# A change to a kernel

A Trainium2 kernel in raw Bass. Each change is traced through the code before it is run; then its result is given, and at the end why.

## The inputs

From the reference program:

~~~python
kernel_name = 'mk_seq_preln_d1_jaxref_r4_3d0f44'
_drawn_inputs = setup_inputs
def setup_inputs(seed: int=0):
    np.random.seed(seed)
    _w = jnp.asarray
    def _L0_attn_setup():
        import jax, jax.numpy as jnp
        import numpy as np
        HIDDEN = 1024
        NUM_HEADS = 32
        HEAD_DIM = HIDDEN // NUM_HEADS
        def _fp8_roundtrip(x):
            return x.astype(jnp.float8_e4m3fn).astype(jnp.float32)
        key = jax.random.key(seed)
        ks = jax.random.split(key, 10)
        B, S = (2, 1024)
        hidden_states = jax.random.normal(ks[0], (B, S, HIDDEN), dtype=jnp.float32)
        scale = 0.02
        def lin(kw, kb):
            w = jax.random.normal(kw, (HIDDEN, HIDDEN), dtype=jnp.float32) * scale
            b = jax.random.normal(kb, (HIDDEN,), dtype=jnp.float32) * scale
            return (w, b)
        wq, bq = lin(ks[1], ks[2])
        wk, bk = lin(ks[3], ks[4])
        wv, bv = lin(ks[5], ks[6])
        wl, bl = lin(ks[7], ks[8])
        wq, bq = (_fp8_roundtrip(wq), _fp8_roundtrip(bq))
        wk, bk = (_fp8_roundtrip(wk), _fp8_roundtrip(bk))
        wv, bv = (_fp8_roundtrip(wv), _fp8_roundtrip(bv))
        return {'hidden_states': hidden_states, 'wq': wq, 'bq': bq, 'wk': wk, 'bk': bk, 'wv': wv, 'bv': bv, 'wl': wl, 'bl': bl}
    _L0_attn_in = _L0_attn_setup()
    def _L0_ffn_setup():
        import jax, jax.numpy as jnp
        import numpy as np
        B, S, D_IN, D_OUT = (2, 512, 1024, 1024)
        E, K, R = (8, 2, 16)
        SCALING = 32.0 / 16.0
        key = jax.random.key(seed)
        ks = jax.random.split(key, 6)
        x = jax.random.normal(ks[0], (B, S, D_IN), dtype=jnp.float32)
        gate_w = jax.random.normal(ks[1], (E, D_IN), dtype=jnp.float32) * 0.02
        base_w = jax.random.normal(ks[2], (D_OUT, D_IN), dtype=jnp.float32) * 0.02
        base_b = jax.random.normal(ks[3], (D_OUT,), dtype=jnp.float32) * 0.02
        lora_A = jax.random.normal(ks[4], (E, R, D_IN), dtype=jnp.float32) * 0.02
        lora_B = jax.random.normal(ks[5], (E, D_OUT, R), dtype=jnp.float32) * 0.02
        return {'x': x, 'gate_w': gate_w, 'base_w': base_w, 'base_b': base_b, 'lora_A': lora_A, 'lora_B': lora_B}
    _L0_ffn_in = _L0_ffn_setup()
    _d = {'L0_attn_hidden_states': _L0_attn_in['hidden_states'], 'L0_attn_wq': _L0_attn_in['wq'], 'L0_attn_bq': _L0_attn_in['bq'], 'L0_attn_wk': _L0_attn_in['wk'], 'L0_attn_bk': _L0_attn_in['bk'], 'L0_attn_wv': _L0_attn_in['wv'], 'L0_attn_bv': _L0_attn_in['bv'], 'L0_attn_wl': _L0_attn_in['wl'], 'L0_attn_bl': _L0_attn_in['bl'], 'L0_ffn_gate_w': _L0_ffn_in['gate_w'], 'L0_ffn_base_w': _L0_ffn_in['base_w'], 'L0_ffn_base_b': _L0_ffn_in['base_b'], 'L0_ffn_lora_A': _L0_ffn_in['lora_A'], 'L0_ffn_lora_B': _L0_ffn_in['lora_B']}
    _x0 = _d['L0_attn_hidden_states']
    _d['L0_attn_hidden_states'] = jax.random.normal(jax.random.fold_in(jax.random.key(seed), 1), (2, 2048, 1024), dtype=_x0.dtype)
    del _x0
    return _d
def setup_inputs(seed=0):
    import zlib
    import numpy as np
    out = dict(_drawn_inputs(seed))
    spreads = {}
    factors = {'L0_attn_bq': 31.796, 'L0_attn_bk': 25.72, 'L0_attn_bv': 8.0, 'L0_ffn_base_b': 3.589}
    for name, (base, spread) in spreads.items():
        noise = np.random.default_rng([zlib.crc32(name.encode()), seed]).standard_normal(out[name].shape)
        drawn = base * np.exp(spread * noise) if base else spread * noise
        out[name] = jnp.asarray(drawn.astype(out[name].dtype))
    for name, factor in factors.items():
        out[name] = (out[name] * factor).astype(out[name].dtype)
    return out
~~~

## The kernel

This version passes the check below. Parts that the changes do not touch are left out, as marked.

~~~python
from contextlib import ExitStack
import concourse.bass as bass
from concourse import mybir
P = 128
QD = 32
NQ = P // QD
HID = 1024
HEADS = 32
HD = HID // HEADS
assert HD == QD and HEADS == QD
KC = HID // P
HALF = 512
NB = HID // HALF
EXPERTS = 8
RANK = 16
ER = EXPERTS * RANK
AG = ER + EXPERTS
LORA_SCALING = 32.0 / 16.0
LN_EPS = 1e-5
X_SCALE_EXP = 8
W_SCALE_EXP = 14
A_SCALE_EXP = 14
SCORE_SCALE = 1.0 / float(HD) ** 0.5
ALU = mybir.AluOpType
ACT = mybir.ActivationFunctionType
AX = mybir.AxisListType
F32 = mybir.dt.float32
F16 = mybir.dt.float16
I32 = mybir.dt.int32
U32 = mybir.dt.uint32
RMAX = bass.bass_isa.ReduceOp.max
GROUPS = ("k", "q", "v", "base")
MATRICES = ("ag", "q", "k", "v", "base")
AG_, A_, B_, V_, BASE_ = range(len(MATRICES))
def block_kernel(nc, x, wT, agT, lora_b, biases, out):
    T = x.shape[0] // P
    with ExitStack() as ctx:
        def sb(name, shape, dt=F32):
            return ctx.enter_context(nc.sbuf_tensor(name, shape, dt))
        def ps(name, shape, dt=F32):
            return ctx.enter_context(nc.psum_tensor(name, shape, dt))
        def sem(name):
            return ctx.enter_context(nc.semaphore(name))
        w_hi = {g: sb(f"w_hi_{g}", [P, KC, HID], F16) for g in ("k", "q")}
        w_lo = {g: sb(f"w_lo_{g}", [P, KC, HID], F16) for g in ("k", "q")}
        v_parts = sb("v_parts", [P, 2, KC, HID], F16)
        base_parts = sb("base_parts", [P, KC, 2, HID], F16)
        w_hi["v"], w_lo["v"] = v_parts[:, 0, :, :], v_parts[:, 1, :, :]
        w_hi["base"], w_lo["base"] = base_parts[:, :, 0, :], base_parts[:, :, 1, :]
# ... lines 50 to 81 left out
        NG = len(MATRICES)
# ... lines 83 to 99 left out
        acc_to_a = sb("acc_to_a", [P, 3])
        block_diag_len = QD * P
        work = sb("work", [P, block_diag_len + 10 * HID])
        at = [0]
        def carve(n):
            at[0] += n
            return work[:, at[0] - n:at[0]]
        stage = work[:, 0:KC * HID].rearrange("p (k n) -> p k n", k=KC)
        diag = carve(block_diag_len).bitcast(F16).rearrange("p (t a c) -> p t a c", t=QD, a=2)
        soft = carve(HID)
        res = carve(HID)
        x1 = carve(HID)
        y = carve(HID)
        assert at[0] == KC * HID
        ld = carve(HID)
        xn = carve(HID)
        ev = carve(HID)
        moving_parts = carve(HID).bitcast(F16).rearrange("p (t a c) -> p t a c", t=QD, a=2)
        turned = carve(HID)
        spread_parts = carve(HID).bitcast(F16).rearrange("p (t a c) -> p t a c", t=QD, a=2)
        ag_stage = work[:, at[0] - 3 * HID:at[0] - 3 * HID + KC * AG].rearrange("p (k n) -> p k n", k=KC)
        assert KC * AG <= 2 * HID
        q_stage = v_parts[:, :, :, :].rearrange("p a k n -> p (a k n)").bitcast(F32).rearrange(
            "p (k n) -> p k n", k=KC)
        base_slots = base_parts[:, :, :, :].rearrange("p k a n -> p (k a n)").bitcast(F32).rearrange(
            "p (k n) -> p k n", k=KC)
        HK = KC // 2
        SHIFT = 3
        staged = {MATRICES[A_]: [stage[:, k, :] for k in range(KC)],
                  "ag": [ag_stage[:, k, :] for k in range(KC)],
                  MATRICES[B_]: [q_stage[:, k, :] for k in range(KC)],
                  "v": [stage[:, k, :] for k in range(KC)],
                  "base": [base_slots[:, SHIFT + k, :] if k < KC - SHIFT else stage[:, k, :] for k in range(KC)]}
        order = {g: [*range(KC)] if g in ("ag", "base") else [*range(HK, KC), *range(HK)] for g in MATRICES}
        lo_flag_int = sb("lo_flag_int", [P, 1], I32)
        x_hi = sb("x_hi", [P, KC, P], F16)
# ... lines 136 to 138 left out
        row_hi = sb("row_hi", [P, HID], F16)
# ... lines 140 to 155 left out
        attn_ps = ps("attn_ps", [P, HID])
# ... lines 157 to 178 left out
        diag_zero = sem("diag_zero")
# ... lines 180 to 188 left out
        row_summed = sem("row_summed")
# ... lines 190 to 196 left out
        row1_lo = sem("row1_lo")
        xhi_ready = sem("xhi_ready")
        xlo_ready = sem("xlo_ready")
# ... lines 200 to 208 left out
        a_hi_ready = sem("a_hi_ready")
        b_hi_ready = sem("b_hi_ready")
        v_hi_ready = sem("v_hi_ready")
        p_hi_ready = sem("p_hi_ready")
        a_lo_ready = sem("a_lo_ready")
# ... lines 214 to 216 left out
        adiag_ready = sem("adiag_ready")
        vdiag_ready = sem("vdiag_ready")
# ... lines 219 to 226 left out
        ctx_acc = sem("ctx_acc")
        ctx_turned = sem("ctx_turned")
# ... lines 229 to 235 left out
        row2_lo = sem("row2_lo")
        x2hi_ready = sem("x2hi_ready")
# ... lines 238 to 251 left out
        lowt_ready = sem("lowt_ready")
        base_acc = sem("base_acc")
        base_free = sem("base_free")
        block = ctx.enter_context(nc.Block())
        FIRST, SECOND = MATRICES[A_], MATRICES[B_]
        turned3 = turned.rearrange("p (t c) -> p t c", t=QD)
        A_ACT, A_DVE = (0, 1), (2, 3)
        V_ACT, V_DVE = (0, 1, 2), (3,)
        def spread_quadrant(copy, g, ready):
            s = slice(g * QD, (g + 1) * QD)
            copy(diag[s, :, :, s], spread_parts[s, :, :, :]).then_inc(ready, 1)
        A_STEPS = 9
        act_hi = {"ag": 6, "k": 6, "q": 6, "v": KC, "base": KC}
        act_before = {g: sum(act_hi[m] for m in MATRICES[:j]) for j, g in enumerate(MATRICES)}
        n_split = NG * KC
        def rows(ap, t):
            return ap[bass.ds(t * P, P), :]
        def pipeline(eng, step, tail):
            step(0, prev=False, nxt=True)
            with eng.Fori(1, T - 1) as t:
                step(t, prev=True, nxt=True)
            step(T - 1, prev=True, nxt=False)
            tail(T)
        @block.sync
        def _(sp):
            sp.dma_start(ld, rows(x, 0)).then_inc(ld_loaded, 16)
            def turn1_hi(t):
                sp.wait_ge(row1_hi, t + 1)
                sp.dma_start_transpose(x_hi[:, :, :], row_hi[:, :]).then_inc(xhi_ready, 16)
            def turn1_lo(t):
                sp.wait_ge(row1_lo, t + 1)
                sp.dma_start_transpose(x_lo[:, :, :], row_lo[:, :]).then_inc(xlo_ready, 16)
            def turn2_hi(p):
                sp.wait_ge(row2_hi, p + 1)
                sp.dma_start_transpose(x2_hi[:, :, :], row_hi[:, :]).then_inc(x2hi_ready, 16)
            def turn2_lo(p):
                sp.wait_ge(row2_lo, p + 1)
                sp.dma_start_transpose(x2_lo[:, :, :], row_lo[:, :]).then_inc(x2lo_ready, 16)
            def load(g):
                src = wT[GROUPS.index(g)]
                for k in order[g]:
                    if g == "v":
                        sp.wait_ge(w_lo_done, A_ * KC + order[FIRST].index(k) + 1)
                    elif g == "base" and k >= KC - SHIFT:
                        sp.wait_ge(w_lo_done, V_ * KC + order["v"].index(k) + 1)
                    sp.dma_start(staged[g][k], src[k * P:(k + 1) * P, :]).then_inc(w_loaded[g][k], 16)
            sp.dma_start(ag_stage, agT.rearrange("(k p) n -> p k n", p=P)).then_inc(ag_loaded, 16)
            load(FIRST)
            turn1_hi(0)
            turn1_lo(0)
            load(SECOND)
            for g in MATRICES[1:]:
                b = GROUPS.index(g)
                sp.dma_start(bias[g][:, :], biases[b:b + 1, :].to_broadcast([P, HID])).then_inc(const_loaded, 16)
            sp.dma_start(lora_up[:, :], lora_b).then_inc(const_loaded, 16)
            sp.wait_ge(xn_ready0, 1)
            sp.dma_start(ld, rows(x, 1)).then_inc(ld_loaded, 16)
            load("v")
            load("base")
            def step(t, prev, nxt):
                if prev:
                    sp.wait_ge(x1_ready, t)
                    sp.dma_start(res, rows(x, t)).then_inc(res_loaded, 16)
                    turn2_hi(t - 1)
                if prev:
                    turn2_lo(t - 1)
                if t + 2 < T:
                    sp.wait_ge(centred, t + 1)
                    sp.dma_start(ld, rows(x, t + 2)).then_inc(ld_loaded, 16)
                if nxt:
                    sp.wait_ge(v_acc, 2 * t + 2)
                    turn1_hi(t + 1)
                    turn1_lo(t + 1)
                if prev:
                    sp.wait_ge(base_free, 2 * t + 2)
                    sp.dma_start(rows(out, t - 1), y).then_inc(y_stored, 16)
                else:
                    sp.wait_ge(w_lo_done, n_split)
                    sp.dma_start(res, rows(x, 0)).then_inc(res_loaded, 16)
            step(0, prev=False, nxt=True)
            for t in range(1, T - 1):
# ... lines 333 to 335 left out
            turn2_lo(T - 1)
            sp.wait_ge(base_free, 2 * T + 2)
            sp.dma_start(rows(out, T - 1), y).then_inc(y_stored, 16)
            sp.wait_ge(y_stored, 16 * (T + 1))
        @block.gpsimd
        def _(pool):
            nc.gpsimd.memset(ident[:, :], 0.0).then_inc(ident_zero, 1)
            pool.wait_ge(ident_zero, 1)
            nc.gpsimd.affine_select(out=ident[:, :], in_=ident[:, :], compare_op=ALU.not_equal, fill=1.0, base=0,
                                    pattern=[[-1, P]], channel_multiplier=1).then_inc(consts_set, 1)
            for e in range(EXPERTS):
                nc.gpsimd.memset(expert_no[:, e:e + 1], float(e)).then_inc(consts_set, 1)
            nc.gpsimd.memset(eps_sum[:, :], HID * LN_EPS).then_inc(consts_set, 1)
            nc.gpsimd.memset(pow_half[:, :], -0.5).then_inc(consts_set, 1)
            nc.gpsimd.memset(x_scale[:, :], 2.0 ** X_SCALE_EXP * float(HID) ** 0.5).then_inc(consts_set, 1)
            pool.wait_ge(consts_set, EXPERTS + 4)
            def row_root(t):
                pool.wait_ge(squared, t)
                nc.gpsimd.tensor_tensor(var1[:, :], square_sum[:, :], eps_sum[:, :], ALU.add).then_inc(var_ready1, 1)
                pool.wait_ge(var_ready1, t)
                nc.gpsimd.tensor_tensor(root1[:, :], var1[:, :], pow_half[:, :], ALU.pow).then_inc(root_ready1, 1)
                pool.wait_ge(root_ready1, t)
                nc.gpsimd.tensor_tensor(rstd1[:, :], root1[:, :], x_scale[:, :], ALU.mult).then_inc(rstd_ready1, 1)
            def root(t, var_done, rstd_done):
                pool.wait_ge(var_done, t + 1)
                nc.gpsimd.tensor_tensor(rstd2[:, :], var2[:, :], pow_half[:, :], ALU.pow).then_inc(rstd_done, 1)
            def second_lo(t):
                pool.wait_ge(b_hi_ready, t + 1)
                nc.gpsimd.tensor_tensor(moving_parts[:, :, 1, :], turned3, moving_parts[:, :, 0, :],
                                        ALU.subtract).then_inc(b_lo_ready, 1)
            def v_low(t):
                pool.wait_ge(v_hi_ready, t + 1)
                nc.gpsimd.tensor_tensor(spread_parts[:, :, 1, :], turned3, spread_parts[:, :, 0, :],
                                        ALU.subtract).then_inc(v_lo_ready, 1)
            def base_bias(p):
                pool.wait_ge(xn2_ready, p + 1)
                nc.gpsimd.tensor_tensor(x1, x1, bias["base"][:, :], ALU.add).then_inc(x1_biased, 1)
            def matrix_max(j):
                pool.wait_ge(max_part, j + 1)
                nc.gpsimd.partition_all_reduce(w_max[:, j:j + 1], w_part_max[:, j:j + 1], P, RMAX).then_inc(max_all, 1)
            root(0, var_ready0, rstd_ready0)
            for j in range(BASE_):
                matrix_max(j)
            pool.drain()
            pool.wait_ge(w_lo_done, BASE_ * KC)
            nc.gpsimd.memset(work[:, 0:block_diag_len], 0.0).then_inc(diag_zero, 1)
            pool.wait_ge(const_loaded, 16 * (len(GROUPS) + 1))
            def step(t, prev, nxt):
                if prev:
                    root(t - 1, var_ready2, rstd_ready2)
                if nxt:
                    row_root(t + 1)
                second_lo(t)
                v_low(t)
                if prev:
                    base_bias(t - 1)
                else:
                    pool.wait_ge(lo_flagged, 1)
                    nc.gpsimd.partition_all_reduce(lo_flag_all[:, :], lo_flag[:, :], P, RMAX).then_inc(lo_reduced, 1)
                    matrix_max(BASE_)
            def tail(t):
                root(t - 1, var_ready2, rstd_ready2)
                base_bias(t - 1)
            pipeline(pool, step, tail)
        @block.scalar
        def _(act):
            magnitudes = [part[:, :, :].rearrange("p k n -> p (k n)") for part in (x2_hi, x2_lo)]
            def sums(g):
                j = MATRICES.index(g)
                for i, k in enumerate(order[g]):
                    if g == "ag":
                        act.wait_ge(ag_loaded, 16)
                    else:
                        act.wait_ge(w_loaded[g][k], 16)
                    n = j * KC + i
                    if n >= 2:
                        act.wait_ge(sum_chunk, n - 1)
                    nc.scalar.activation(magnitudes[n % 2][:, 0:staged[g][k].shape[-1]], staged[g][k], ACT.Abs,
                                         accum_out=w_chunk_sum[:, j, k:k + 1]).then_inc(sum_chunk, 1)
            def high_parts(g, hi):
                j = MATRICES.index(g)
                act.wait_ge(scale_ready, j + 1)
                for k in order[g][:act_hi[g]]:
                    if g == "base" and k >= SHIFT:
                        act.wait_ge(w_lo_done, BASE_ * KC + k - SHIFT + 1)
                    nc.scalar.activation(hi[:, k, :], staged[g][k], ACT.Copy,
                                         scale=w_scale[:, j:j + 1]).then_inc(w_hi_act, 1)
            act.wait_ge(xn_ready0, 1)
            nc.scalar.copy(row_hi[:, :], xn).then_inc(row1_hi, 1)
            sums("ag")
            sums(FIRST)
# ... lines 427 to 430 left out
            sums("v")
            act.wait_ge(const_loaded, 16 * (len(GROUPS) + 1))
            for i in range(3):
                nc.scalar.activation(ev, biases_sb[:, i, :], ACT.Abs,
# ... lines 435 to 441 left out
            def row2_high(p, turned_before):
                act.wait_ge(xn2_ready, p + 1)
                act.wait_ge(xhi_ready, turned_before)
                nc.scalar.copy(row_hi[:, :], xn).then_inc(row2_hi, 1)
            def centre(t, prev):
                act.wait_ge(ld_loaded, 16 * (t + 1))
                if prev:
                    act.wait_ge(x2hi_ready, 16 * (t - 1))
                else:
                    act.wait_ge(xhi_ready, 16)
                nc.scalar.activation(row_hi[:, :], ld, ACT.Copy, accum_out=row_sum[:, :]).then_inc(row_summed, 1)
                act.wait_ge(row_summed, t)
                nc.scalar.mul(neg_mean[:, :], row_sum[:, :], -1.0 / HID).then_inc(mean_ready, 1)
                act.wait_ge(mean_ready, t)
                if prev:
                    act.wait_ge(row2_lo, t - 1)
                else:
                    act.wait_ge(row1_lo, 1)
                nc.scalar.activation(xn, ld, ACT.Identity, bias=neg_mean[:, 0:1]).then_inc(centred, 1)
                act.wait_ge(centred, t)
                nc.scalar.activation(row_hi[:, :], xn, ACT.Square, accum_out=square_sum[:, :]).then_inc(squared, 1)
            def row1_high(t):
                act.wait_ge(rstd_ready1, t)
                nc.scalar.activation(row_hi[:, :], xn, ACT.Copy, scale=rstd1[:, 0:1]).then_inc(row1_hi, 1)
            def gate_exp(p):
                act.wait_ge(gap_ready, p + 1)
                nc.scalar.activation(e2[:, :], gap[:, :], ACT.Exp).then_inc(e2_ready, 1)
            def low_copy(p):
                act.wait_ge(low_turned, p + 1)
                nc.scalar.copy(low[:, :], low_ps[:, 2 * P:3 * P]).then_inc(lowt_ready, 1)
            def step(t, prev, nxt):
                if prev:
                    row2_high(t - 1, 16 * (t + 1))
                act.wait_ge(at_ready, t + 1)
                if prev:
                    act.wait_ge(vdiag_ready, NQ * t)
                nc.scalar.copy(spread_parts[:, :, 0, :], turned3).then_inc(a_hi_ready, 1)
                if not prev:
                    act.wait_ge(diag_zero, 1)
                else:
                    act.wait_ge(ctx_acc, t)
                act.wait_ge(a_lo_ready, t + 1)
                for g in A_ACT:
                    spread_quadrant(nc.scalar.copy, g, adiag_ready)
                if nxt:
                    centre(t + 1, prev)
                act.wait_ge(bt_ready, t + 1)
                nc.scalar.copy(moving_parts[:, :, 0, :], turned3).then_inc(b_hi_ready, 1)
                if nxt:
                    row1_high(t + 1)
                if not prev:
                    sums("base")
                act.wait_ge(vt_ready, t + 1)
                act.wait_ge(adiag_ready, NQ * (t + 1))
                nc.scalar.copy(spread_parts[:, :, 0, :], turned3).then_inc(v_hi_ready, 1)
                if prev:
                    gate_exp(t - 1)
                act.wait_ge(shifted, t + 1)
                nc.scalar.activation(soft, soft, ACT.Exp, scale=score_undo[:, 0:1]).then_inc(exped, 1)
                act.wait_ge(v_lo_ready, t + 1)
                act.wait_ge(scored, t + 1)
                spread_quadrant(nc.scalar.copy, V_ACT[0], vdiag_ready)
                if prev:
                    low_copy(t - 1)
                act.wait_ge(pt_ready, t + 1)
                nc.scalar.copy(moving_parts[:, :, 0, :], turned3).then_inc(p_hi_ready, 1)
                for g in V_ACT[1:]:
                    spread_quadrant(nc.scalar.copy, g, vdiag_ready)
                if not prev:
                    high_parts("base", w_hi["base"])
            def tail(t):
                row2_high(t - 1, 16 * t)
                gate_exp(t - 1)
                low_copy(t - 1)
            pipeline(act, step, tail)
        @block.vector
        def _(dve):
# ... lines 519 to 555 left out
            def lora_scaling():
                nc.vector.tensor_tensor(lora_scale0[:, :], w_undo[:, AG_:AG_ + 1], w_scale[:, BASE_:BASE_ + 1],
                                        ALU.mult).then_inc(lora_scaled, 1)
                dve.wait_ge(lora_scaled, 1)
                nc.vector.tensor_scalar(lora_scale[:, :], lora_scale0[:, :], 2.0 ** X_SCALE_EXP * LORA_SCALING,
                                        None, ALU.mult).then_inc(lora_scaled, 1)
                dve.wait_ge(lora_scaled, 2)
            def flag_low_parts():
                dve.wait_ge(lo_squared, 1)
                nc.vector.tensor_reduce(lo_top[:, :], low_ps[:, 0:P], AX.X, ALU.max,
                                        apply_absolute_value=True).then_inc(lo_step, 1)
                dve.wait_ge(lo_step, 1)
                nc.vector.tensor_scalar(lo_flag[:, :], lo_top[:, :], 0.0, None, ALU.not_equal).then_inc(lo_flagged, 1)
            def publish_flag():
                dve.wait_ge(lo_reduced, 1)
                nc.vector.tensor_copy(lo_flag_int[:, :], lo_flag_all[:, :]).then_inc(flag_ready, 1)
            def ln_stats(t, i, src, mean_done, var_done):
                for h in range(2):
                    nc.vector.bn_stats(stats[:, i, h, :], src[:, h * HALF:(h + 1) * HALF])
                dve.drain()
                nc.vector.bn_aggr(mv[:, i, :], stats[:, i, :, :].rearrange("p a b -> p (a b)")).then_inc(mean_done, 1)
                dve.wait_ge(mean_done, t + 1)
                nc.vector.tensor_scalar(var2[:, :], mv[:, i, 1:2], 2.0 ** (-2 * X_SCALE_EXP),
                                        LN_EPS * 2.0 ** (-2 * X_SCALE_EXP), ALU.mult, ALU.add).then_inc(var_done, 1)
            def normalise(t, i, src, rstd_done, ready):
                dve.wait_ge(rstd_done, t + 1)
                nc.vector.tensor_scalar(xn, src, mv[:, i, 0:1], rstd2[:, 0:1], ALU.subtract, ALU.mult).then_inc(ready, 1)
            a_steps = [0]
            def a_next(instruction):
                instruction.then_inc(a_step, 1)
                a_steps[0] += 1
                dve.wait_ge(a_step, a_steps[0])
# ... lines 588 to 604 left out
            def add_bias(t, n, g, bank, acc_done, biased):
                dve.wait_ge(acc_done, 2 * t + n + 1)
                i = MATRICES.index(g) - A_
                s = slice(n * HALF, (n + 1) * HALF)
                nc.vector.scalar_tensor_tensor(out=ev[:, s], in0=acc[bank][:, :], scalar=acc_to_a[:, i:i + 1],
                                               in1=bias[g][:, s], op0=ALU.mult, op1=ALU.add).then_inc(biased, 1)
# ... lines 611 to 614 left out
            dve.wait_ge(row1_hi, 1)
            nc.vector.tensor_tensor(row_lo[:, :], xn, row_hi[:, :], ALU.subtract).then_inc(row1_lo, 1)
            scale("ag")
            scale(FIRST)
# ... lines 619 to 623 left out
            attention_scales()
            dve.wait_ge(const_loaded, 16 * (len(GROUPS) + 1))
            dve.wait_ge(consts_set, EXPERTS + 4)
            def gate_top(p):
                dve.wait_ge(ag_acc, p + 1)
                nc.vector.tensor_scalar(logits[:, :], low_ps[:, ER:AG], w_undo[:, AG_:AG_ + 1], None,
                                        ALU.mult)
                dve.drain()
                nc.vector.max(best[:, :], logits[:, :]).then_inc(best_ready, 1)
                dve.wait_ge(best_ready, p + 1)
                nc.vector.tensor_tensor(gap[:, :], best[:, 1:2], best[:, 0:1], ALU.subtract).then_inc(gap_ready, 1)
# ... lines 635 to 658 left out
            def finish(p, n):
                s = slice(n * HALF, (n + 1) * HALF)
                if n == 0:
                    dve.wait_ge(x1_biased, p + 1)
                    dve.wait_ge(y_stored, 16 * (p + 1))
                dve.wait_ge(base_acc, 2 * p + n + 1)
                nc.vector.scalar_tensor_tensor(out=y[:, s], in0=dense_acc[n][:, :], scalar=w_undo[:, BASE_:BASE_ + 1],
                                               in1=x1[:, s], op0=ALU.mult, op1=ALU.add).then_inc(base_free, 1)
            def attention_end(p):
                dve.wait_ge(ctx_acc, p + 1)
                dve.wait_ge(p_lo_ready, p + 1)
                nc.vector.transpose(turned.rearrange("p (h d) -> p h d", h=HEADS),
                                    attn_ps[:, :].rearrange("p (t h) -> p h t", t=QD)).then_inc(ctx_turned, 1)
                dve.wait_ge(ctx_turned, p + 1)
                dve.wait_ge(res_loaded, 16 * (p + 1))
                dve.wait_ge(base_free, 2 * p + 2)
                nc.vector.scalar_tensor_tensor(out=x1, in0=turned, scalar=ctx_undo[:, 0:1], in1=res, op0=ALU.mult,
                                               op1=ALU.add).then_inc(x1_ready, 1)
                dve.wait_ge(x1_ready, p + 1)
                ln_stats(p, 1, x1, mean_ready2, var_ready2)
            def norm2(p, rows_before):
                dve.wait_ge(row1_lo, rows_before)
                normalise(p, 1, x1, rstd_ready2, xn2_ready)
            def row2_low(p):
                dve.wait_ge(row2_hi, p + 1)
                dve.wait_ge(xlo_ready, 16 * (p + 2))
                nc.vector.tensor_tensor(row_lo[:, :], xn, row_hi[:, :], ALU.subtract).then_inc(row2_lo, 1)
            def row1_low(t, prev):
                dve.wait_ge(row1_hi, t + 1)
                if prev:
                    dve.wait_ge(x2lo_ready, 16 * (t - 1))
                else:
                    dve.wait_ge(xlo_ready, 16)
                nc.vector.scalar_tensor_tensor(out=row_lo[:, :], in0=xn, scalar=rstd1[:, 0:1], in1=row_hi[:, :],
                                               op0=ALU.mult, op1=ALU.subtract).then_inc(row1_lo, 1)
            def turn_first(t):
                dve.wait_ge(a_biased, 2 * t + 2)
                nc.vector.transpose(turned.rearrange("p (t h) -> p h t", t=QD), ev_heads).then_inc(at_ready, 1)
            def first_low(t):
                dve.wait_ge(a_hi_ready, t + 1)
                nc.vector.tensor_tensor(spread_parts[:, :, 1, :], turned3, spread_parts[:, :, 0, :],
                                        ALU.subtract).then_inc(a_lo_ready, 1)
            def step(t, prev, nxt):
                if prev:
                    dve.wait_ge(vt_ready, t)
                    add_bias(t, 0, FIRST, 0, a_acc, a_biased)
                    attention_end(t - 1)
# ... lines 706 to 710 left out
                    row2_low(t - 1)
                    first_low(t)
                else:
                    first_low(t)
                    dve.wait_ge(at_ready, 1)
                    add_bias(t, 0, SECOND, 2, b_acc, b_biased)
                if not prev:
                    dve.wait_ge(diag_zero, 1)
                dve.wait_ge(a_lo_ready, t + 1)
                for g in A_DVE:
                    spread_quadrant(nc.vector.tensor_copy, g, adiag_ready)
                add_bias(t, 1, SECOND, 0, b_acc, b_biased)
                dve.wait_ge(b_biased, 2 * t + 2)
                dve.wait_ge(a_lo_ready, t + 1)
                nc.vector.transpose(turned.rearrange("p (t h) -> p h t", t=QD), ev_heads).then_inc(bt_ready, 1)
                dve.wait_ge(bt_ready, t + 1)
                add_bias(t, 0, "v", 1, v_acc, v_biased)
# ... lines 728 to 731 left out
                dve.wait_ge(b_lo_ready, t + 1)
                nc.vector.transpose(turned.rearrange("p (t d) -> p d t", t=QD),
                                    ev.rearrange("p (h d) -> p d h", h=HEADS)).then_inc(vt_ready, 1)
                if prev:
                    gate_top(t - 1)
# ... lines 737 to 751 left out
                dve.wait_ge(inv_ready, t + 1)
                if not prev:
                    publish_flag()
                nc.vector.scalar_tensor_tensor(out=s3, in0=s3, scalar=2.0 ** A_SCALE_EXP,
                                               in1=inv[:, :].unsqueeze(2).to_broadcast([P, QD, QD]), op0=ALU.mult,
                                               op1=ALU.mult).then_inc(prob_ready, 1)
                dve.wait_ge(prob_ready, t + 1)
                dve.wait_ge(v_lo_ready, t + 1)
                nc.vector.transpose(turned, soft).then_inc(pt_ready, 1)
                for g in V_DVE:
                    spread_quadrant(nc.vector.tensor_copy, g, vdiag_ready)
                dve.wait_ge(p_hi_ready, t + 1)
                nc.vector.tensor_tensor(moving_parts[:, :, 1, :], turned3, moving_parts[:, :, 0, :],
                                        ALU.subtract).then_inc(p_lo_ready, 1)
                if prev:
                    finish(t - 1, 0)
                    finish(t - 1, 1)
                else:
                    scale("base")
                    split("base", w_hi["base"], w_lo["base"])
                    dve.wait_ge(undo_ready, NG)
                    lora_scaling()
            def tail(t):
                attention_end(t - 1)
                norm2(t - 1, t)
                dve.wait_ge(row2_hi, t)
                nc.vector.tensor_tensor(row_lo[:, :], xn, row_hi[:, :], ALU.subtract).then_inc(row2_lo, 1)
                gate_top(t - 1)
                gate_rest(t - 1)
                finish(t - 1, 0)
                finish(t - 1, 1)
# ... lines 783 to 789 left out
        def _(pe):
            pe.wait_ge(consts_set, EXPERTS + 4)
            def project(g, n, bank, done, any_low):
                cols = slice(n * HALF, (n + 1) * HALF)
# ... lines 794 to 803 left out
                for k in range(KC):
                    mm = nc.tensor.matmul(dst, x_lo[:, k, :], w_hi[g][:, k, cols], start=False, stop=(k == KC - 1))
                mm.then_inc(done, 1)
            def square_low_parts(g):
                for k in range(KC):
                    for c in range(HID // P):
                        part = w_lo[g][:, k, c * P:(c + 1) * P]
                        mm = nc.tensor.matmul(low_ps[:, 0:P], part, part, start=(g == FIRST and k == 0 and c == 0),
                                              stop=(g == "v" and k == KC - 1 and c == HID // P - 1))
                if g == "v":
                    mm.then_inc(lo_squared, 1)
            terms = ((0, 0), (0, 1), (1, 0))
            def attend(done):
                for i in range(QD):
                    for n, (spread_part, moving_part) in enumerate(terms):
                        mm = nc.tensor.matmul(attn_ps[:, i * QD:(i + 1) * QD], diag[:, i, spread_part, :],
                                              moving_parts[:, i, moving_part, :], start=(n == 0),
                                              stop=(n == len(terms) - 1))
                mm.then_inc(done, 1)
            def experts(p):
                pe.wait_ge(x2hi_ready, 16 * (p + 1))
                pe.wait_ge(x2lo_ready, 16 * (p + 1))
                pe.wait_ge(lowt_ready, p + 1)
                dst = low_ps[:, 0:AG]
                for k in range(KC):
                    nc.tensor.matmul(dst, x2_hi[:, k, :], ag_hi[:, k, :], start=(k == 0), stop=False)
                    nc.tensor.matmul(dst, x2_hi[:, k, :], ag_lo[:, k, :], start=False, stop=False)
                    mm = nc.tensor.matmul(dst, x2_lo[:, k, :], ag_hi[:, k, :], start=False, stop=(k == KC - 1))
                mm.then_inc(ag_acc, 1)
            def turn_low(p):
                pe.wait_ge(low_ready, p + 1)
                nc.tensor.transpose(low_ps[:, 2 * P:3 * P], low[:, :], ident[:, :]).then_inc(low_turned, 1)
            parts_of = ((x2_hi, w_hi["base"]), (x2_hi, w_lo["base"]), (x2_lo, w_hi["base"]))
            def dense(n, first, last):
                cols = slice(n * HALF, (n + 1) * HALF)
                for k in range(first, last):
                    for m, (rows_part, w_part) in enumerate(parts_of):
                        nc.tensor.matmul(dense_acc[n][:, :], rows_part[:, k, :], w_part[:, k, cols],
                                         start=(k == 0 and m == 0), stop=False)
            def dense_lora(p):
                pe.wait_ge(lowt_ready, p + 2)
                for n in range(NB):
                    nc.tensor.matmul(dense_acc[n][:, :], low[:, :], lora_up[:, n * HALF:(n + 1) * HALF],
                                     start=False, stop=True).then_inc(base_acc, 1)
            def dense_all(p):
                pe.wait_ge(base_free, 2 * p + 1)
                dense(0, 0, KC)
                pe.wait_ge(base_free, 2 * p + 2)
                dense(1, 0, KC // 2)
                turn_low(p)
                dense(1, KC // 2, KC)
                dense_lora(p)
            def context(p):
                pe.wait_ge(vdiag_ready, NQ * (p + 1))
                pe.wait_ge(p_lo_ready, p + 1)
                attend(ctx_acc)
            any_low = [None]
            def step(t, prev, nxt):
                pe.wait_ge(xhi_ready, 16 * (t + 1))
                pe.wait_ge(xlo_ready, 16 * (t + 1))
                if prev:
                    pe.wait_ge(b_biased, 2 * t)
                else:
                    pe.wait_ge(w_lo_done, (A_ + 1) * KC)
                project(FIRST, 0, 0, a_acc, any_low[0])
                if prev:
                    context(t - 1)
                    pe.wait_ge(v_biased, 2 * t - 1)
                project(FIRST, 1, 1, a_acc, any_low[0])
                if prev:
                    pe.wait_ge(v_biased, 2 * t)
                else:
                    pe.wait_ge(w_lo_done, (B_ + 1) * KC)
                project(SECOND, 0, 2, b_acc, any_low[0])
                pe.wait_ge(a_biased, 2 * t + 1)
                project(SECOND, 1, 0, b_acc, any_low[0])
                if not prev:
                    square_low_parts(FIRST)
                    square_low_parts(SECOND)
                    pe.wait_ge(w_lo_done, (V_ + 1) * KC)
                pe.wait_ge(a_biased, 2 * t + 2)
                project("v", 0, 1, v_acc, any_low[0])
                pe.wait_ge(b_biased, 2 * t + 1)
                project("v", 1, 2, v_acc, any_low[0])
                if prev:
                    experts(t - 1)
                    pe.wait_ge(ctx_turned, t)
                pe.wait_ge(adiag_ready, NQ * (t + 1))
                pe.wait_ge(b_lo_ready, t + 1)
                attend(scored)
                if prev:
                    pe.wait_ge(w_lo_done, n_split)
                    dense_all(t - 1)
                else:
                    square_low_parts("v")
                    pe.wait_ge(flag_ready, 1)
                    any_low[0] = pe.value_load(lo_flag_int[0:1, 0:1], min_val=0, max_val=1)
            def tail(t):
                context(t - 1)
                experts(t - 1)
                dense_all(t - 1)
            pipeline(pe, step, tail)
def kernel(**inputs):
# ... lines 907 to 909 left out
    def get(name):
        return np.asarray(inputs[name])
    x = get("L0_attn_hidden_states")
    B, S, D = x.shape
# ... lines 914 to 923 left out
    args = [nc.dram_tensor(n, a.shape, mybir.dt.from_np(a.dtype), kind="ExternalInput").ap()
            for n, a in arrays.items()]
    out = nc.dram_tensor("out_dram", (B * S, D), F32, kind="ExternalOutput").ap()
# ... lines 927 to 930 left out
~~~

## The check

Each version is built for the chip and then run in the instruction-level simulator with its race detector on. The run must end, and the outputs must be finite and agree with the reference within bounds. A version can fail by a data race, a semaphore race, a deadlock, NaN or inf, wrong values, a read of memory that it has not written, or a refusal by the build. The simulator fills memory that was never written with NaN and refuses most reads of bytes that still belong to an earlier tile.

## Change 1, to the kernel above

~~~diff
--- before.py
+++ after.py
@@ -30,7 +30,7 @@
 U32 = mybir.dt.uint32
 RMAX = bass.bass_isa.ReduceOp.max
 GROUPS = ("k", "q", "v", "base")
-MATRICES = ("ag", "q", "k", "v", "base")
+MATRICES = ("ag", "k", "q", "v", "base")
 AG_, A_, B_, V_, BASE_ = range(len(MATRICES))
 def block_kernel(nc, x, wT, agT, lora_b, biases, out):
     T = x.shape[0] // P
@@ -105,7 +105,7 @@
             at[0] += n
             return work[:, at[0] - n:at[0]]
         stage = work[:, 0:KC * HID].rearrange("p (k n) -> p k n", k=KC)
-        diag = carve(block_diag_len).bitcast(F16).rearrange("p (t a c) -> p t a c", t=QD, a=2)
+        diag = carve(block_diag_len).bitcast(F16).rearrange("p (a g t c) -> p a g t c", a=2, g=NQ, t=QD)
         soft = carve(HID)
         res = carve(HID)
         x1 = carve(HID)
@@ -114,9 +114,10 @@
         ld = carve(HID)
         xn = carve(HID)
         ev = carve(HID)
-        moving_parts = carve(HID).bitcast(F16).rearrange("p (t a c) -> p t a c", t=QD, a=2)
+        dense_parts = carve(HID).bitcast(F16).rearrange("p (t a c) -> p t a c", t=QD, a=2)
         turned = carve(HID)
-        spread_parts = carve(HID).bitcast(F16).rearrange("p (t a c) -> p t a c", t=QD, a=2)
+        k_parts = carve(HID).bitcast(F16).rearrange("p (a t c) -> p a t c", t=QD, a=2)
+        v_parts_t = k_parts.rearrange("p a t c -> p (a t c)").rearrange("p (t a c) -> p t a c", t=QD, a=2)
         ag_stage = work[:, at[0] - 3 * HID:at[0] - 3 * HID + KC * AG].rearrange("p (k n) -> p k n", k=KC)
         assert KC * AG <= 2 * HID
         q_stage = v_parts[:, :, :, :].rearrange("p a k n -> p (a k n)").bitcast(F32).rearrange(
@@ -255,11 +256,11 @@
         block = ctx.enter_context(nc.Block())
         FIRST, SECOND = MATRICES[A_], MATRICES[B_]
         turned3 = turned.rearrange("p (t c) -> p t c", t=QD)
-        A_ACT, A_DVE = (0, 1), (2, 3)
-        V_ACT, V_DVE = (0, 1, 2), (3,)
-        def spread_quadrant(copy, g, ready):
-            s = slice(g * QD, (g + 1) * QD)
-            copy(diag[s, :, :, s], spread_parts[s, :, :, :]).then_inc(ready, 1)
+        C_ACT_FIRST, C_ACT_LAST, C_DVE = (0, 1), (2,), (3,)
+        def spread_v(copy, c):
+            for j in range(NQ):
+                src = v_parts_t[j * QD:(j + 1) * QD, c::NQ, :, :].rearrange("p t a c -> p a t c")
+                copy(diag[c * QD:(c + 1) * QD, :, c, j::NQ, :], src).then_inc(vdiag_ready, 1)
         A_STEPS = 9
         act_hi = {"ag": 6, "k": 6, "q": 6, "v": KC, "base": KC}
         act_before = {g: sum(act_hi[m] for m in MATRICES[:j]) for j, g in enumerate(MATRICES)}
@@ -308,13 +309,29 @@
             sp.dma_start(ld, rows(x, 1)).then_inc(ld_loaded, 16)
             load("v")
             load("base")
+            def spread_k(a, t):
+                for j in range(NQ):
+                    s = slice(j * QD, (j + 1) * QD)
+                    sp.dma_start(diag[s, a, j, :, :], k_parts[s, a, :, :]).then_inc(adiag_ready, 16)
+            def first_hi(t):
+                sp.wait_ge(a_hi_ready, t + 1)
+                if t > 0:
+                    sp.wait_ge(ctx_acc, t)
+                else:
+                    sp.wait_ge(diag_zero, 1)
+                spread_k(0, t)
+            def first_lo(t):
+                sp.wait_ge(a_lo_ready, t + 1)
+                spread_k(1, t)
             def step(t, prev, nxt):
                 if prev:
                     sp.wait_ge(x1_ready, t)
                     sp.dma_start(res, rows(x, t)).then_inc(res_loaded, 16)
                     turn2_hi(t - 1)
+                first_hi(t)
                 if prev:
                     turn2_lo(t - 1)
+                first_lo(t)
                 if t + 2 < T:
                     sp.wait_ge(centred, t + 1)
                     sp.dma_start(ld, rows(x, t + 2)).then_inc(ld_loaded, 16)
@@ -361,11 +378,11 @@
                 nc.gpsimd.tensor_tensor(rstd2[:, :], var2[:, :], pow_half[:, :], ALU.pow).then_inc(rstd_done, 1)
             def second_lo(t):
                 pool.wait_ge(b_hi_ready, t + 1)
-                nc.gpsimd.tensor_tensor(moving_parts[:, :, 1, :], turned3, moving_parts[:, :, 0, :],
+                nc.gpsimd.tensor_tensor(dense_parts[:, :, 1, :], turned3, dense_parts[:, :, 0, :],
                                         ALU.subtract).then_inc(b_lo_ready, 1)
             def v_low(t):
                 pool.wait_ge(v_hi_ready, t + 1)
-                nc.gpsimd.tensor_tensor(spread_parts[:, :, 1, :], turned3, spread_parts[:, :, 0, :],
+                nc.gpsimd.tensor_tensor(v_parts_t[:, :, 1, :], turned3, v_parts_t[:, :, 0, :],
                                         ALU.subtract).then_inc(v_lo_ready, 1)
             def base_bias(p):
                 pool.wait_ge(xn2_ready, p + 1)
@@ -447,16 +464,14 @@
                 act.wait_ge(ld_loaded, 16 * (t + 1))
                 if prev:
                     act.wait_ge(x2hi_ready, 16 * (t - 1))
+                    act.wait_ge(row2_lo, t - 1)
                 else:
                     act.wait_ge(xhi_ready, 16)
+                    act.wait_ge(row1_lo, 1)
                 nc.scalar.activation(row_hi[:, :], ld, ACT.Copy, accum_out=row_sum[:, :]).then_inc(row_summed, 1)
                 act.wait_ge(row_summed, t)
                 nc.scalar.mul(neg_mean[:, :], row_sum[:, :], -1.0 / HID).then_inc(mean_ready, 1)
                 act.wait_ge(mean_ready, t)
-                if prev:
-                    act.wait_ge(row2_lo, t - 1)
-                else:
-                    act.wait_ge(row1_lo, 1)
                 nc.scalar.activation(xn, ld, ACT.Identity, bias=neg_mean[:, 0:1]).then_inc(centred, 1)
                 act.wait_ge(centred, t)
                 nc.scalar.activation(row_hi[:, :], xn, ACT.Square, accum_out=square_sum[:, :]).then_inc(squared, 1)
@@ -474,39 +489,35 @@
                     row2_high(t - 1, 16 * (t + 1))
                 act.wait_ge(at_ready, t + 1)
                 if prev:
-                    act.wait_ge(vdiag_ready, NQ * t)
-                nc.scalar.copy(spread_parts[:, :, 0, :], turned3).then_inc(a_hi_ready, 1)
-                if not prev:
-                    act.wait_ge(diag_zero, 1)
-                else:
-                    act.wait_ge(ctx_acc, t)
-                act.wait_ge(a_lo_ready, t + 1)
-                for g in A_ACT:
-                    spread_quadrant(nc.scalar.copy, g, adiag_ready)
+                    act.wait_ge(vdiag_ready, 4 * NQ * t)
+                nc.scalar.copy(k_parts[:, 0, :, :], turned3).then_inc(a_hi_ready, 1)
                 if nxt:
                     centre(t + 1, prev)
                 act.wait_ge(bt_ready, t + 1)
-                nc.scalar.copy(moving_parts[:, :, 0, :], turned3).then_inc(b_hi_ready, 1)
+                if prev:
+                    act.wait_ge(ctx_acc, t)
+                nc.scalar.copy(dense_parts[:, :, 0, :], turned3).then_inc(b_hi_ready, 1)
                 if nxt:
                     row1_high(t + 1)
                 if not prev:
                     sums("base")
                 act.wait_ge(vt_ready, t + 1)
-                act.wait_ge(adiag_ready, NQ * (t + 1))
-                nc.scalar.copy(spread_parts[:, :, 0, :], turned3).then_inc(v_hi_ready, 1)
+                act.wait_ge(adiag_ready, 2 * 16 * NQ * (t + 1))
+                nc.scalar.copy(v_parts_t[:, :, 0, :], turned3).then_inc(v_hi_ready, 1)
                 if prev:
                     gate_exp(t - 1)
                 act.wait_ge(shifted, t + 1)
                 nc.scalar.activation(soft, soft, ACT.Exp, scale=score_undo[:, 0:1]).then_inc(exped, 1)
                 act.wait_ge(v_lo_ready, t + 1)
                 act.wait_ge(scored, t + 1)
-                spread_quadrant(nc.scalar.copy, V_ACT[0], vdiag_ready)
+                for c in C_ACT_FIRST:
+                    spread_v(nc.scalar.copy, c)
                 if prev:
                     low_copy(t - 1)
                 act.wait_ge(pt_ready, t + 1)
-                nc.scalar.copy(moving_parts[:, :, 0, :], turned3).then_inc(p_hi_ready, 1)
-                for g in V_ACT[1:]:
-                    spread_quadrant(nc.scalar.copy, g, vdiag_ready)
+                nc.scalar.copy(dense_parts[:, :, 0, :], turned3).then_inc(p_hi_ready, 1)
+                for c in C_ACT_LAST:
+                    spread_v(nc.scalar.copy, c)
                 if not prev:
                     high_parts("base", w_hi["base"])
             def tail(t):
@@ -667,8 +678,8 @@
             def attention_end(p):
                 dve.wait_ge(ctx_acc, p + 1)
                 dve.wait_ge(p_lo_ready, p + 1)
-                nc.vector.transpose(turned.rearrange("p (h d) -> p h d", h=HEADS),
-                                    attn_ps[:, :].rearrange("p (t h) -> p h t", t=QD)).then_inc(ctx_turned, 1)
+                nc.vector.transpose(turned.rearrange("p (h d) -> p d h", h=HEADS),
+                                    attn_ps[:, :].rearrange("p (t d) -> p d t", t=QD)).then_inc(ctx_turned, 1)
                 dve.wait_ge(ctx_turned, p + 1)
                 dve.wait_ge(res_loaded, 16 * (p + 1))
                 dve.wait_ge(base_free, 2 * p + 2)
@@ -696,7 +707,7 @@
                 nc.vector.transpose(turned.rearrange("p (t h) -> p h t", t=QD), ev_heads).then_inc(at_ready, 1)
             def first_low(t):
                 dve.wait_ge(a_hi_ready, t + 1)
-                nc.vector.tensor_tensor(spread_parts[:, :, 1, :], turned3, spread_parts[:, :, 0, :],
+                nc.vector.tensor_tensor(k_parts[:, 1, :, :], turned3, k_parts[:, 0, :, :],
                                         ALU.subtract).then_inc(a_lo_ready, 1)
             def step(t, prev, nxt):
                 if prev:
@@ -714,11 +725,6 @@
                     first_low(t)
                     dve.wait_ge(at_ready, 1)
                     add_bias(t, 0, SECOND, 2, b_acc, b_biased)
-                if not prev:
-                    dve.wait_ge(diag_zero, 1)
-                dve.wait_ge(a_lo_ready, t + 1)
-                for g in A_DVE:
-                    spread_quadrant(nc.vector.tensor_copy, g, adiag_ready)
                 add_bias(t, 1, SECOND, 0, b_acc, b_biased)
                 dve.wait_ge(b_biased, 2 * t + 2)
                 dve.wait_ge(a_lo_ready, t + 1)
@@ -758,10 +764,10 @@
                 dve.wait_ge(prob_ready, t + 1)
                 dve.wait_ge(v_lo_ready, t + 1)
                 nc.vector.transpose(turned, soft).then_inc(pt_ready, 1)
-                for g in V_DVE:
-                    spread_quadrant(nc.vector.tensor_copy, g, vdiag_ready)
+                for c in C_DVE:
+                    spread_v(nc.vector.tensor_copy, c)
                 dve.wait_ge(p_hi_ready, t + 1)
-                nc.vector.tensor_tensor(moving_parts[:, :, 1, :], turned3, moving_parts[:, :, 0, :],
+                nc.vector.tensor_tensor(dense_parts[:, :, 1, :], turned3, dense_parts[:, :, 0, :],
                                         ALU.subtract).then_inc(p_lo_ready, 1)
                 if prev:
                     finish(t - 1, 0)
@@ -814,11 +820,13 @@
                     mm.then_inc(lo_squared, 1)
             terms = ((0, 0), (0, 1), (1, 0))
             def attend(done):
-                for i in range(QD):
-                    for n, (spread_part, moving_part) in enumerate(terms):
-                        mm = nc.tensor.matmul(attn_ps[:, i * QD:(i + 1) * QD], diag[:, i, spread_part, :],
-                                              moving_parts[:, i, moving_part, :], start=(n == 0),
-                                              stop=(n == len(terms) - 1))
+                for i4 in range(QD // NQ):
+                    for n, (dense_part, spread_part) in enumerate(terms):
+                        for c in range(NQ):
+                            i = i4 * NQ + c
+                            mm = nc.tensor.matmul(attn_ps[c * QD:(c + 1) * QD, i4 * P:(i4 + 1) * P],
+                                                  dense_parts[:, i, dense_part, :], diag[:, spread_part, :, i, :],
+                                                  start=(n == 0), stop=(n == len(terms) - 1))
                 mm.then_inc(done, 1)
             def experts(p):
                 pe.wait_ge(x2hi_ready, 16 * (p + 1))
@@ -854,7 +862,7 @@
                 dense(1, KC // 2, KC)
                 dense_lora(p)
             def context(p):
-                pe.wait_ge(vdiag_ready, NQ * (p + 1))
+                pe.wait_ge(vdiag_ready, 4 * NQ * (p + 1))
                 pe.wait_ge(p_lo_ready, p + 1)
                 attend(ctx_acc)
             any_low = [None]
@@ -888,7 +896,7 @@
                 if prev:
                     experts(t - 1)
                     pe.wait_ge(ctx_turned, t)
-                pe.wait_ge(adiag_ready, NQ * (t + 1))
+                pe.wait_ge(adiag_ready, 2 * 16 * NQ * (t + 1))
                 pe.wait_ge(b_lo_ready, t + 1)
                 attend(scored)
                 if prev:
~~~

### Trace

1. Hunks in order.
 - `MATRICES` swaps q and k, so `FIRST` is k and `SECOND` is q.
 - `diag` is re-viewed as [P, a, g, t, c].
 - `moving_parts` becomes `dense_parts`. `spread_parts` becomes `k_parts` [P, a, t, c], aliased by `v_parts_t` [P, t, a, c].
 - `spread_quadrant` becomes `spread_v`: four copies per c, each incrementing `vdiag_ready`.
 - SP gains `spread_k`, `first_hi` and `first_lo`: eight DMAs per t on `adiag_ready`.
 - Pool has renames only.
 - ACT: `centre` waits on `row2_lo`/`row1_lo` earlier, the `A_ACT` copies go, the `ctx_acc` wait moves, and thresholds change.
 - DVE: the `attention_end` views change, the `A_DVE` copies and their waits go, and `C_DVE` uses `spread_v`.
 - PE: `attend` has dense stationary and diag moving; thresholds become `4 * NQ` and `2 * 16 * NQ`.

2. Swap of names. `load` indexes `wT` by `GROUPS`, which is unchanged, and biases likewise. `staged` uses `MATRICES[A_]`/`[B_]`, and `order` has every name in `MATRICES`. `act_hi` is 6 for both. `w_hi`/`w_lo` are keyed by name. `attention_scales`, `project`, `scale` and `split` are wholly or partly left out; the printed callers pass names or positions, nothing more can be settled there.

3. Sizes. `diag` has 4096 fp32 columns, which is 8192 fp16 = 2·4·32·32. `k_parts` has 2048 fp16 = 2·32·32. The carve total is unchanged.

4. Are the scores the same numbers? After the bt transpose, `turned[(g,d), t, h]` holds token g·32+t. `diag[s, a, j, :, :]` from `k_parts[s, a, :, :]` fills only block g' = j in quadrant j; the rest stays zero from the memset. For i = i4·4+c the stationary is `dense_parts[:, i, part, :]`, [128, 32] of q. The moving operand `diag[:, a, :, i, :]` is [128, 4, 32]. The output at partition c·32+hq, column i4·128+g·32+hk, is q·k of token (g, i). So in the t-like index u = i4·4+g, each group of 32 columns is still one row over hk. The printed `s3` code scales each [P, u] row by its own `inv`; a row-wise softmax does not care which token a row belongs to. Lines 737 to 751 are left out.

5. Does V follow the permuted tokens? `nc.vector.transpose(turned, soft)` gives `turned[(c,hk), u, hq]`, with u = i4·4+g and token (g, i4·4+c). `spread_v(c)` with j = 1, c = 2 reads quadrant 1, t = 2, 6, …, 30, and writes quadrant 2, block 2, u = 1, 5, …, 29. V of token (1, i4·4+2) thus lands at u = i4·4+1, which matches. The shapes are [32, 2, 8, 32] on both sides.

6. Context output. For i = u = i4·4+g the result goes to partitions g·32+hq, columns i4·128+c'·32+d, so its column group is t = i4·4+c'. `attention_end` takes, for each d, the block [(g,h), t] to [(g,t), h], written at `(h d)`. That is token-major order; the new views are exactly what the new orientation needs.

7. The parts. `terms` is hi·hi, dense-hi·spread-lo, dense-lo·spread-hi: the same three products as before with the sides exchanged.

8. Does a `start` wipe an open group? Within one i4 the order is n = 0 for c = 0..3, then n = 1, then n = 2. Four groups are open in one bank, each in its own quadrant. The Trainium skill's PSUM page clears bits per bank × written quadrant and calls groups in different quadrants independent. Quadrant c sees n = 0, 1, 2 before the next i4, whose columns are disjoint. 128 fp32 columns stay in one bank: i4 = 0..3 in bank 0, 4..7 in bank 1.

9. Operand legality. The outputs start at 0/32/64/96, which the Trainium skill's TensorE page gives as column tile positions, 96 included. K is 128 for all, so no row tiles differ. The 4 × 32 moving pattern against a flat 128 output agrees in count (128). The fp16 copies have three free dims and start on quadrant boundaries; each has a single tensor input, so no pair of inputs starts in different quadrants.

10. `adiag_ready`. Each t adds 2·4·16 = 128. ACT and PE wait for 128(t+1): t = 0 gives 128, t = 1 gives 256, t = 31 gives 4096. Can a later DMA fill the count? `first_hi(t+1)` needs `a_hi_ready` t+2, which ACT issues after passing its own 128(t+1) wait. No.

11. `vdiag_ready`. ACT does c = 0, 1, 2 and DVE c = 3, four each, 16 per t. ACT waits 16t before overwriting `k_parts`, and PE waits 16(t+1) before `attend(ctx_acc)`. The counts agree.

12. Overwrite of `diag` by the K DMA. `first_hi(t)` waits `ctx_acc` t, or `diag_zero` at t = 0. `first_lo` follows on the same sequencer. The ACT V copies wait `scored` and `v_lo_ready`. The DVE copy follows the softmax of the scores, whose left-out start served the old `V_DVE` copy in the same place; `prob_ready` there derives from ACT's `exped` of the scores.

13. `k_parts` and `v_parts_t` interleave differently over the same bytes. `v_hi` touches both K halves, and `act.wait_ge(adiag_ready, 128(t+1))` covers all DMA reads; the lo DMA waited on `a_lo_ready`, so DVE's reads and writes are done too. `first_low(t+1)` waits for `a_hi_ready`, which follows ACT's wait for all 16 V copies.

14. Removed waits on ACT. The old `ctx_acc` and `a_lo_ready` waits also protected other things. `dense_parts` hi is rewritten only after the moved `act.wait_ge(ctx_acc, t)`. `row_hi`, overwritten by `centre`, is read by DVE's `row2_low`: the earlier `row2_lo` wait covers it, and `row1_lo` covers t = 0. `rstd1`: `row2_low(t-1)` in step t follows `row1_low(t)` on DVE, so Pool's rewrite after `squared` stays behind that read.

15. Removed waits on DVE. `ev` upper half is rewritten by `add_bias(t, 1, SECOND, …)` after `first_low` waited for `a_hi_ready`, and ACT issues that only after `at_ready`. `turned` is rewritten after the kept `dve.wait_ge(a_lo_ready, t + 1)`.

16. A cycle through SP? In step 1: `x1_ready` 1, then `turn2_hi(0)`, then `first_hi(1)` on `a_hi_ready` 2. ACT reaches that after `row2_high(0)`, which needs `turn1_hi(1)` from SP step 0. `turn2_lo(0)` needs DVE's `row2_low(0)`, which precedes `first_low(1)`. `centre(2)` needs `x2hi_ready` 16 and `row2_lo` 1, both earlier. The store waits `base_free` 4, reached by `finish(0)` after scores of step 1, whose K DMAs were already issued. Step 0 issues both spreads before its `centred` and `w_lo_done` waits. At T−1 the `centred` and turn1 waits are absent, and no cycle appears.

17. Weighing. The riskiest new access is the SP DMA read of `k_parts` against ACT's `v_hi` rewrite through the aliased view; `act.wait_ge(adiag_ready, 2 * 16 * NQ * (t + 1))` closes it. What stays open is left-out code keyed to q or k, and how the builder takes the 4 × 32 moving pattern. No printed line gives a fault, so a pass is forecast.

Verdict before the run: it passes the check (chance of passing: 80 in 100).

### Result

The version passed the check. It also gave the right result on a Trainium2 chip.

## Why change 1 passed

A near version failed with a data race:

~~~text
RaceCondition: Single-core race (core 0)
WRITE(row_hi) without proper synchronization with prior op READ(row_hi) which is DVE instruction #128, but this WRITE is only synchronized with DVE instructions through #126.
Prior Instruction I-1624 : DVE TensorTensor wait:S[xlo_ready]>=R[DVE_tmp_1621] out=[dt.float16@row_lo_set:[[1024, 128], [1, 1024]]] in=[dt.float32@work_set+9216:[[14336, 128], [1, 1024]], dt.float16@row_hi_set:[[1024, 128], [1, 1024]]] op=AluOpType.subtract  update:S[row2_lo]++1
[cut]
~~~

From that version to this one:

~~~diff
--- before.py
+++ after.py
@@ -465,14 +465,12 @@
                 if prev:
                     act.wait_ge(x2hi_ready, 16 * (t - 1))
+                    act.wait_ge(row2_lo, t - 1)
                 else:
                     act.wait_ge(xhi_ready, 16)
+                    act.wait_ge(row1_lo, 1)
                 nc.scalar.activation(row_hi[:, :], ld, ACT.Copy, accum_out=row_sum[:, :]).then_inc(row_summed, 1)
                 act.wait_ge(row_summed, t)
                 nc.scalar.mul(neg_mean[:, :], row_sum[:, :], -1.0 / HID).then_inc(mean_ready, 1)
                 act.wait_ge(mean_ready, t)
-                if prev:
-                    act.wait_ge(row2_lo, t - 1)
-                else:
-                    act.wait_ge(row1_lo, 1)
                 nc.scalar.activation(xn, ld, ACT.Identity, bias=neg_mean[:, 0:1]).then_inc(centred, 1)
                 act.wait_ge(centred, t)
~~~

The easiest place to break was `row_hi` in `centre`. DVE's `row2_low` reads it in the subtract that increments `row2_lo`; ACT's `activation(row_hi[:, :], ld, ACT.Copy, ...)` in `centre` then overwrites it. In the passing kernel ACT first met `act.wait_ge(a_lo_ready, t + 1)`, ahead of its `A_ACT` copies. DVE issues `row2_low(t - 1)` before `first_low(t)`, so that wait also lay behind the read. The change removes these copies and this wait from ACT.

The near version kept the `row2_lo` wait below the Copy, where it protected only `xn` and the later Square. Its message says a WRITE of `row_hi` is synchronized only through DVE #126, while the READ is #128, a subtract with `update:S[row2_lo]++1`. The wait on `xlo_ready` with a register identifies `row2_low` in the loop; the writer is cut off, but the repair moves the wait above only one write of `row_hi`, the Copy. The `x2hi_ready` wait covers the SP transpose's read, not DVE's.

Here `act.wait_ge(row2_lo, t - 1)` stands before the Copy: `centre(2, prev)` waits for 1, which `row2_low(0)` posts. The first trip uses `row1_lo` 1 likewise. The deciding rule, from code and message: an overwrite by a compute engine needs a wait or an explicit drain that covers every other engine's earlier read of the bytes it overwrites.

The trace in hindsight. The forecast was right. Step 14 decided it: it said the removed waits "also protected other things" and closed `row_hi` with the earlier `row2_lo` and `row1_lo` waits, exactly the lines that separate the two versions. Step 17 nevertheless ranked the `k_parts` alias as the riskiest access; the near run points to `row_hi`.

Recounted: 128 per trip on `adiag_ready`, 16 on `vdiag_ready`, 8192 and 2048 fp16 elements.

Steps 2, 4, 12 and 14 rest partly on left-out code: `project`, `scale` and `split`, the softmax lines, and the call of `row1_low`. Step 16 also needs the initial `base_free` increments, not printed. The pass settles the doubt about code keyed to q or k and about the 4 × 32 moving pattern.

To carry over. When copies move from a compute engine to a DMA queue, list every buffer that the waits removed with them also protected further down that engine's stream, and check that a remaining wait covers each earlier reader before the first overwrite, not merely before a later one.
